# A change to a kernel

A Trainium2 kernel in raw Bass. Each change is traced through the code before it is run; then its result is given, and at the end why.

## The inputs

From the reference program:

~~~python
kernel_name = 'mk_xattn_ffn_d1_seqx_r4_0d354f'
~~~

The reference program's inputs, by name, type and shape:

~~~text
x: float32 [4, 512, 256]
ctx_1024: float32 [4, 512, 256]
mask_Bx1x1xS2_ff0: float32 [4, 1, 1, 512]
L0_xattn_W_Q: float32 [16, 256, 64]
L0_xattn_W_K: float32 [16, 256, 64]
L0_xattn_W_V: float32 [16, 256, 64]
L0_xattn_W_O: float32 [16, 64, 256]
L0_xattn_b_Q: float32 [16, 64]
L0_xattn_b_K: float32 [16, 64]
L0_xattn_b_V: float32 [16, 64]
L0_xattn_b_O: float32 [256]
L0_ffn_shared_w1: float32 [512, 256]
L0_ffn_shared_w2: float32 [256, 512]
L0_ffn_expert_w1: float32 [8, 512, 256]
L0_ffn_expert_w2: float32 [8, 256, 512]
L0_ffn_router_w: float32 [8, 256]
L0_ffn_ln_gamma: float32 [256]
L0_ffn_ln_beta: float32 [256]
~~~

## The kernel

This version passes the check below. Parts that the changes do not touch are left out, as marked.

~~~python
from contextlib import ExitStack
import concourse.bass as bass
from concourse import mybir
F32 = mybir.dt.float32
F32R = mybir.dt.float32r
BF16 = mybir.dt.bfloat16
U32 = mybir.dt.uint32
I32 = mybir.dt.int32
ALU = mybir.AluOpType
ACT = mybir.ActivationFunctionType
AX = mybir.AxisListType
P = 128
B, S, D = 4, 512, 256
T = B * S
NT = T // P
KT = D // P
H, DH = 16, 64
HP = H // 2
HQ = HP // 2
QT = S // P
F = 512
FT = F // P
NE = 8
# ... lines 24 to 38 left out
def attention(nc, ap, zt):
    with ExitStack() as ctx:
        def sb(name, shape, dt=F32):
            return ctx.enter_context(nc.sbuf_tensor(name, shape, dt))
        xh, xl = sb("xh", [P, KT, T], F32R), sb("xl", [P, KT, T], F32R)
# ... lines 44 to 47 left out
def attention_seen_keys(nc, x, ctx_t, mask, wkq, wv, bkq_d, ident_d, zt, xh, xl, lowest, future):
    ctx = ExitStack()
    with ctx:
        def sb(name, shape, dt=F32):
            return ctx.enter_context(nc.sbuf_tensor(name, shape, dt))
        def sem(name):
            return ctx.enter_context(nc.semaphore(name))
        ch, cl = sb("ch", [P, KT, T], F32R), sb("cl", [P, KT, T], F32R)
# ... lines 56 to 68 left out
        wkq_raw, wv_raw = sb("wkq_raw", [P, 2, 2, KT, P]), sb("wv_raw", [P, KT, 2 * P])
        wkq_h, wkq_l = sb("wkq_h", [P, 2, 2, KT, P], F32R), sb("wkq_l", [P, 2, 2, KT, P], F32R)
        wv_h, wv_l = sb("wv_h", [P, KT, 2 * P], F32R), sb("wv_l", [P, KT, 2 * P], F32R)
        bias = sb("bias", [P, HP, 2])
# ... lines 73 to 80 left out
        with nc.sbuf_tensor("xin", [P, B, QT, D], F32) as xin, nc.sbuf_tensor("cin", [P, 2, KT, S], F32) as cin:
# ... lines 82 to 201 left out
        def _(pool):
# ... lines 203 to 231 left out
            def diagonals(first, end):
                for i in range(QT):
                    pool.wait_ge(s_tile, first * QT + i + 1)
                    dg = madd[:, first:end, S_OFF[i] + P * i:S_OFF[i] + P * (i + 1)]
                    pool.tensor_tensor(dg, dg, ignore[:].rearrange("p (o n) -> p o n", o=1).to_broadcast([P, end - first, P]), ALU.add).then_inc(s_tab, 1)
# ... lines 237 to 246 left out
            def probs(turn, u, s):
                n = 2 * u + s
                pool.wait_ge(s_rc, at(turn, s_rc, n + 1))
                for i in range(QT):
                    e = sc[:, n % NSB, S_OFF[i]:S_OFF[i] + S_W[i]]
                    pool.tensor_tensor(e, e, rc[:, n % NSB, i:i + 1].to_broadcast([P, S_W[i]]), ALU.mult).then_inc(s_nrm, 1)
# ... lines 253 to 294 left out
        def _(pe):
            pe.wait_ge(s_const, 32)
            def normal_rows(b):
# ... lines 298 to 300 left out
                for kt in range(KT):
                    for t in range(QT):
                        last = pe.transpose(tps[:, kt, t * P:(t + 1) * P], xin[:, b, t, kt * P:(kt + 1) * P], ident[:])
                last.then_inc(s_xt, 1)
            def project(turn, which, u):
# ... lines 306 to 322 left out
                if which == V_:
                    for m in range(2):
                        t = 2 * c + m
                        tokens = slice(b * S + t * P, b * S + (t + 1) * P)
                        terms = [(a_[:, kt, tokens], w_[:, kt, :]) for kt in range(KT)
# ... lines 328 to 330 left out
                else:
                    high_in, low_in = (ch, cl) if which == K_ else (xh, xl)
                    tokens = slice(b * S, (b + 1) * S)
                    terms = [(w_[:, c, which, kt, :], a_[:, kt, tokens]) for kt in range(KT)
# ... lines 335 to 357 left out
            def transposes(turn, u, s, m):
# ... lines 359 to 363 left out
                before = (m + 1) % 3
                pe.wait_ge(s_pl[before], at(turn, s_pl[before], n + (m == 2)))
# ... lines 366 to 428 left out
        def _(act):
# ... lines 430 to 435 left out
            def mask_tiles(first, end):
                act.wait_ge(s_later if first else s_mask, 16)
                for i in range(QT):
                    act.activation(madd[:, first:end, S_OFF[i]:S_OFF[i] + S_W[i]], maskb[:, first:end, 0:S_W[i]], ACT.Copy, scale=W8).then_inc(s_tile, 1)
# ... lines 440 to 451 left out
            def exps(turn, u, s, i):
# ... lines 453 to 456 left out
                last = act.activation(e, e, ACT.Exp, bias=nm[:, n % NSB, i:i + 1], scale=SCALE,
# ... lines 458 to 536 left out
        def _(dve):
# ... lines 538 to 575 left out
            def masked_max(turn, u, s, i):
# ... lines 577 to 584 left out
                last = dve.tensor_tensor_reduce(out=sc[:, n % NSB, S_OFF[i]:S_OFF[i] + S_W[i]],
                                         in0=sps[:, where, col:col + S_W[i]],
                                         in1=madd[:, b, S_OFF[i]:S_OFF[i] + S_W[i]],
                                         scale=1.0, scalar=-3.0e38, op0=ALU.add, op1=ALU.max,
# ... lines 589 to 689 left out
def attention_all_keys(nc, ap, zt, xh, xl, lowest, future):
    ctx = ExitStack()
    with ctx:
        def sb(name, shape, dt=F32):
            return ctx.enter_context(nc.sbuf_tensor(name, shape, dt))
        def sem(name):
            return ctx.enter_context(nc.semaphore(name))
        ident, ones = sb("ident_a", [P, P]), sb("ones_a", [P, P])
        seen, ignore = sb("seen_a", [P, P]), sb("ignore_a", [P, P])
        bias = sb("bias_a", [P, HP, 2])
# ... lines 700 to 704 left out
        w = sb("w_a", [P, 3, KT, P])
        c = sb("c_a", [P, KT, S])
# ... lines 707 to 717 left out
        nps = ctx.enter_context(nc.psum_tensor("nps_a", [P, 1], F32))
# ... lines 719 to 726 left out
        def loops(eng, turn):
            eng.wait_ge(a_again, 1)
            n = eng.value_load(again[0:1, 0:1], min_val=0, max_val=1)
            with eng.If(n > 0):
                with eng.Fori(0, HP) as hp:
# ... lines 732 to 758 left out
        def _(pe):
            pe.wait_ge(a_near, 3)
            pe.matmul(nps[:], ones[:], nears[:], start=True, stop=True).then_inc(a_count, 1)
            pe.wait_ge(a_in, 32)
            def turn(hp, b, at):
                pe.wait_ge(a_ld, at(a_ld, 48))
                for which, parts in ((0, (c,)), (1, (xh, xl)), (2, (c,))):
                    terms = [(kt, v_) for kt in range(KT) for v_ in parts]
                    for g, (kt, v_) in enumerate(terms):
                        rhs = v_[:, kt, :] if v_ is c else \
                            v_[:].bitcast(F32).rearrange("p k (b n) -> p k b n", b=B)[:, kt, b]
                        last = pe.matmul(pps[:, which, :], w[:, which, kt, :], rhs, start=(g == 0), stop=(g == len(terms) - 1))
# ... lines 771 to 789 left out
        def _(act):
            def turn(hp, b, at):
                for g in range(len(UNITS)):
                    act.wait_ge(a_nm, at(a_nm, g + 1))
                    act.activation(sc[:], sc[:], ACT.Exp, bias=nm[:], scale=SCALE, accum_out=rs[:]).then_inc(a_exp, 1)
            loops(act, turn)
        @block.vector
        def _(dve):
            dve.memset(ones[:], 1.0).then_inc(a_near, 1)
# ... lines 799 to 803 left out
            dve.tensor_scalar(nears[:], nps[:], 1.0, None, ALU.min).then_inc(a_near, 1)
# ... lines 805 to 845 left out
NB = NT + NE - 1
NP = NT // 2
NHALF = 2 * (NE + 1)
W1 = KT * F
SIZES = (FT, KT)
ROWS = FT + KT
def feed_forward(nc, ap, zt, rows_in, rows_out, scales, out):
    ctx = ExitStack()
    with ctx:
        def sb(name, shape, dt=F32):
            return ctx.enter_context(nc.sbuf_tensor(name, shape, dt))
        def ps(name):
            return ctx.enter_context(nc.psum_tensor(name, [P, 2, 512], F32))
        def sem(name):
            return ctx.enter_context(nc.semaphore(name))
        def over(pieces):
            held = ExitStack()
            with held:
                return [held.enter_context(nc.sbuf_tensor(name, shape, dt)) for name, shape, dt in pieces]
# ... lines 865 to 871 stand in the diff
        NW = 6
        ww, zero = over([("ww", [P, NW, W1], F32), ("zero", [P, D], F32)])
        s12 = sb("s12", [P, NE + 1, F + D])
# ... lines 875 to 880 stand in the diff
        below = sb("below", [P, 2, W1], BF16)
        rows = sb("rows", [P, 3, D])
        wr, wrh, wrl = sb("wr", [P, KT, NE]), sb("wrh", [P, KT, NE], F32R), sb("wrl", [P, KT, NE], F32R)
        bv = sb("bv", [P, HP])
# ... lines 885 to 890 stand in the diff
        size_rows = sb("size_rows", [P, P])
        stats = sb("stats2", [P, 2, 2, 6])
        mv = sb("mv2", [P, 2, 2, 2])
        ve, rstd = sb("ve2", [P, 2, 2]), sb("rstd2", [P, 2, 2])
        neg_half = sb("neg_half2", [P, 2])
        numbers = sb("numbers", [P, NB])
# ... lines 897 to 903 stand in the diff
        first = sb("first", [P, NE])
        end = sb("end", [P, NE])
        pairs = sb("pairs", [P, NE, NE])
        pos = sb("pos", [P, NT, NE])
        fslot, slot = sb("fslot", [P, NT]), sb("slot", [P, NT], U32)
        ended = sb("ended", [P, NB, NE])
        ends_before = sb("ends_before", [P, NB])
        fexp = sb("fexp", [P, NB])
# ... lines 912 to 918 stand in the diff
        r_abs, r_size, r_below, r_sign, r_tern, r_wt, r_ev = (sem(n) for n in ("r_abs", "r_size", "r_below", "r_sign", "r_tern", "r_wt", "r_ev"))
        r_s12 = sem("r_s12")
        r_o, r_res, r_ve, r_pow, r_h = (sem(n) for n in ("r_o", "r_res", "r_ve", "r_pow", "r_h"))
        r_ht, r_hh, r_hl, r_log, r_link, r_e, r_ez, r_hot, r_cnt, r_slot = (sem(n) for n in (
            "r_ht", "r_hh", "r_hl", "r_log", "r_link", "r_e", "r_ez", "r_hot", "r_cnt", "r_slot"))
        g_f, g_s, g_h, g_l, g_y, g_sc, g_add = (sem(n) for n in ("g_f", "g_s", "g_h", "g_l", "g_y", "g_sc", "g_add"))
        f_ld, f_st = [sem("f_ld0"), sem("f_ld1")], [sem("f_st0"), sem("f_st1")]
        f_ht, f_hh, f_hl, f_f, f_z, f_silu, f_gt, f_gh, f_gl, f_y, f_yb = (sem(n) for n in (
# ... lines 927 to 936 stand in the diff
        REST = range(LEAD.stop + UN * BODY, NB + 2)
        assert NB == 23 and REST.start + 3 < NB
        def after(eng, s, n):
            j, m = n
            if not isinstance(j, int) or UN * j + m >= 0:
                eng.wait_ge(s, j * UN + (m + 1))
        def after_dma(eng, s, n):
            j, m = n
            if not isinstance(j, int) or UN * j + m >= 0:
                eng.wait_ge(s[m % 2], j * (16 * UN // 2) + 16 * (m // 2 + 1))
# ... lines 947 to 977 left out
        def _(sp):
            zv = zt.rearrange("h p (c q) -> c p h q", q=2 * P)
            xv = ap["x"].rearrange("(t p) d -> p t d", p=P)
            def heads_in(p):
                if p > 1:
                    sp.wait_ge(r_o, 2 * p - 2)
                sp.dma_start(zs[:, p % 2], zv[p]).then_inc(r_z[p % 2], 16)
# ... lines 985 to 988 left out
            for d, s in ((wo, "wo"), (bv, "bv"), (rows, "rows")):
# ... lines 990 to 1005 left out
            weights_in(NHALF - 1)
            sp.wait_ge(r_gp, 1)
            sp.dma_start(rows_in.rearrange("(n p) d -> p n d", p=P),
                         zero[:].rearrange("p (o d) -> p o d", o=1).to_broadcast([P, NB, D])).then_inc(r_fill, 16)
            sp.wait_ge(r_ev, 2 * SIZED_AFTER + 1)
            sp.dma_start(scales, size_rows[0:ROWS * (NE + 1), :]).then_inc(r_s12, 16)
            sp.wait_ge(r_s12, 16)
            sp.wait_ge(r_tern, NHALF)
            sp.wait_ge(r_fill, 16)
            sp.dma_start(s12[:].rearrange("p e n -> p (e n)"),
                         scales.rearrange("(o a) n -> o (a n)", o=1).to_broadcast([P, (NE + 1) * (F + D)])).then_inc(r_s12, 16)
            def step(i):
# ... lines 1018 to 1022 left out
                if there(n):
                    if isinstance(n[0], int) and n[1] == 0:
                        sp.wait_ge(f_sct, 16 * NT)
# ... lines 1026 to 1031 left out
            sp.wait_ge(f_out, 16 * B)
        @block.gpsimd
        def _(pool):
            pool.memset(zero[:], 0.0).then_inc(r_gp, 1)
            pool.memset(neg_half[:], -0.5).then_inc(r_gp, 1)
            pool.memset(ones[:], 1.0).then_inc(r_gp, 1)
            pool.iota(numbers[:], pattern=[[1, NB]], base=0, channel_multiplier=0,
                      allow_small_or_imprecise_dtypes=True).then_inc(r_gp, 1)
            pool.wait_ge(r_gp, 4)
            pool.affine_select(out=before[:], in_=ones[:], compare_op=ALU.is_gt, fill=0.0, base=0,
# ... lines 1042 to 1047 stand in the diff
            def below_minus(k):
                if k % 2 == 0:
                    return
                n, w = SIZES[k % 2], W1 // SIZES[k % 2]
                pool.wait_ge(r_size, 2 * k + 2)
                pool.wait_ge(r_w[k % NW], 16 * (k // NW + 1))
                if k > 1:
                    pool.wait_ge(r_tern, k - 1)
                for j in range(n):
                    last = pool.tensor_scalar(below[:, k % 2, j * w:(j + 1) * w], ww[:, k % NW, j * w:(j + 1) * w], -1.0, half_size[:, k, j:j + 1],
# ... lines 1058 to 1072 left out
            for t in range(NT):
# ... lines 1074 to 1079 left out
            below_minus(NHALF - 1)
            pool.wait_ge(r_fill, 16)
            pool.wait_ge(r_slot, 1)
            for t in range(NT):
# ... lines 1084 to 1086 left out
            for t in range(NT):
                pool.indirect_dma_start(yrt[:, t, :], None, rows_out, bass.IndirectOffsetOnAxis(ap=slot[:, t:t + 1], axis=0)).then_inc(f_rt[t // QT], 16)
        @block.tensor
        def _(pe):
            pieces = [0]
            def project(t):
                pe.wait_ge(r_z[t // 2 % 2], 16 * (t // 4 + 1))
                if t > 1:
                    pe.wait_ge(r_res, t - 1)
                for g in range(HP):
                    last = pe.matmul(aps[:, t % 2, 0:D], zs[:, t // 2 % 2, g, t % 2 * P:(t % 2 + 1) * P], wo[:, g, :], start=(g == 0), stop=(g == HP - 1))
                last.then_inc(r_o, 1)
            def turned(p):
# ... lines 1100 to 1106 stand in the diff
                last.then_inc(r_ht, 1)
            def logits(p):
                pe.wait_ge(r_hl, p + 1)
# ... lines 1110 to 1115 stand in the diff
                    for g, (kt, (v, w)) in enumerate((kt, vw) for kt in range(KT) for vw in terms):
                        last = pe.matmul(rps[:, q, t, :], v[:, b, kt, cols], w[:, kt, :], start=(g == 0), stop=(g == 2 * len(terms) - 1))
                last.then_inc(r_log, 1)
# ... lines 1119 to 1126 stand in the diff
                pe.wait_ge(r_tern, k + 1)
                if k == 0:
                    pe.wait_ge(r_id, 17)
                for x in range(2):
                    c = pieces[0]
                    pieces[0] += 1
                    if c > 1:
                        pe.wait_ge(r_ev, c - 1)
                    if k % 2 == 0:
                        blocks = [j * D + x * P for j in range(FT)]
                    else:
                        blocks = [i * F + ft * P for ft in (2 * x, 2 * x + 1) for i in range(KT)]
                    for n, col in enumerate(blocks):
                        last = pe.matmul(cps[:, c % 2, n * P:(n + 1) * P], tern[:, k, col:col + P], identb[:], start=True, stop=True)
                    last.then_inc(r_wt, 1)
            def size_columns():
                pe.wait_ge(r_size, 2 * NHALF)
                c = pieces[0]
                pieces[0] += 1
                pe.wait_ge(r_ev, c - 1)
# ... lines 1147 to 1166 stand in the diff
            pe.wait_ge(r_in, 48)
            pe.wait_ge(r_bv, 1)
            for g in range(HP):
                last = pe.matmul(cps[:, 0, 0:D], bvw[:, g, :], wo[:, g, :], start=(g == 0), stop=(g == HP - 1))
            last.then_inc(r_bo, 1)
            for t in range(NT):
# ... lines 1173 to 1215 stand in the diff
                    k = n[1] % 2
                    after_dma(pe, f_ld, n)
                    after(pe, f_hl, i(0))
                    for kt in range(KT):
                        last = pe.transpose(bps[:, k, kt * P:(kt + 1) * P], hb[:, k, kt * P:(kt + 1) * P], ident[:])
                    last.then_inc(f_ht, 1)
                n = i(1)
                if there(n):
                    k = n[1] % 2
                    e = block_expert(n)
                    after(pe, f_hl, n)
                    after(pe, f_z, i(-1))
                    parts = [(v, kt) for kt in range(KT) for v in (hh, hl)]
                    for v, kt in parts:
                        last = pe.matmul(dps[:, k, :], v[:, k, kt, :], t1[:, bass.ds(e, 1), kt, :].rearrange("p o n -> p (o n)"),
                                         start=((v, kt) == parts[0]), stop=((v, kt) == parts[-1]))
                    last.then_inc(f_f, 1)
                n = i(0)
                if there(n):
# ... lines 1235 to 1237 left out
                    for j in range(FT):
# ... lines 1239 to 1241 left out
                if there(n):
# ... lines 1243 to 1246 left out
                    parts = [(v, j) for j in range(FT) for v in (gh, gl)]
                    for v, j in parts:
                        last = pe.matmul(aps[:, k, 0:D], v[:, k, j, :], t2[:, bass.ds(e, 1), j, :].rearrange("p o n -> p (o n)"),
                                         start=((v, j) == parts[0]), stop=((v, j) == parts[-1]))
                    last.then_inc(f_y, 1)
            pe.wait_ge(r_ev, 2 * NHALF + 1)
            pe.wait_ge(g_s, EARLY * FT)
            pe.wait_ge(g_sc, EARLY * QT)
# ... lines 1255 to 1257 left out
            for b in range(EARLY, B):
                for j in range(FT):
                    shared_in(b, j)
                for t in range(QT):
                    shared_out(b, t)
        @block.scalar
        def _(act):
            pieces = [0]
            def sizes(k):
                n, w = SIZES[k % 2], W1 // SIZES[k % 2]
                act.wait_ge(r_w[k % NW], 16 * (k // NW + 1))
                if k:
                    act.wait_ge(r_abs, k)
                for j in range(n):
                    last = act.activation(absolute[:, j * w:(j + 1) * w], ww[:, k % NW, j * w:(j + 1) * w], ACT.Abs, accum_out=sized[:, k, j:j + 1])
                last.then_inc(r_abs, 1)
            def signs(k):
                n, w = SIZES[k % 2], W1 // SIZES[k % 2]
# ... lines 1276 to 1281 left out
            def h_high(p):
                act.wait_ge(r_ht, p + 1)
                b, q = p // 2, p % 2
                act.activation(hsh[:, b, :, q * 2 * P:(q + 1) * 2 * P], bps[:, p % 2, :].rearrange("p (k n) -> p k n", k=KT), ACT.Copy).then_inc(r_hh, 1)
            def router_exp(b):
                act.wait_ge(r_e, b + 1)
                act.activation(small[:, b % 2, 1], small[:, b % 2, 0], ACT.Exp).then_inc(r_ez, 1)
            def turned(k):
                e = k // 2
                for x in range(2):
                    c = pieces[0]
                    pieces[0] += 1
                    act.wait_ge(r_wt, c + 1)
                    dst = t1[:, e, x, :] if k % 2 == 0 else t2[:, e, 2 * x:2 * x + 2, :].rearrange("p t n -> p (t n)")
                    act.activation(dst, cps[:, c % 2, :], ACT.Copy).then_inc(r_ev, 1)
            def size_columns():
                c = pieces[0]
                pieces[0] += 1
                act.wait_ge(r_wt, c + 1)
                act.activation(size_rows[0:ROWS * (NE + 1), :], cps[0:ROWS * (NE + 1), c % 2, 0:P], ACT.Copy).then_inc(r_ev, 1)
            def shared_act(b, j):
                i = b * FT + j
# ... lines 1304 to 1310 stand in the diff
                act.activation(uh[:, j, :], uf[:, i % 2], ACT.Copy).then_inc(g_h, 1)
            for k in range(3):
                sizes(k)
            signs(0)
            for t in range(NT):
                if t % 2 and t >= 3:
# ... lines 1317 to 1351 stand in the diff
                    k = n[1] % 2
                    after(act, f_ht, n)
                    after(act, f_f, i(0))
                    act.activation(hh[:, k].rearrange("p t n -> p (t n)"), bps[:, k, 0:D], ACT.Copy).then_inc(f_hh, 1)
                n = i(0)
                if there(n):
                    k = n[1] % 2
                    after(act, f_gt, n)
                    after(act, f_y, i(-2))
                    act.activation(gh[:, k].rearrange("p t n -> p (t n)"), cps[:, k, :], ACT.Copy).then_inc(f_gh, 1)
                n = i(1)
                if there(n):
# ... lines 1364 to 1366 left out
                    act.activation(gf[:, k], zf[:, k], ACT.Silu).then_inc(f_silu, 1)
            schedule(act, step)
            for b in range(EARLY, B):
                for j in range(FT):
                    shared_act(b, j)
        @block.vector
        def _(dve):
# ... lines 1374 to 1378 left out
            def residual(t):
# ... lines 1380 to 1383 left out
                dve.tensor_tensor(x2[:, t], aps[:, k, 0:D], x2[:, t], ALU.add).then_inc(r_res, 1)
                dve.wait_ge(r_res, t + 1)
# ... lines 1386 to 1389 left out
            def normal(p):
                dve.wait_ge(r_pow, p + 1)
                for k in range(2):
                    t = 2 * p + k
                    dve.scalar_tensor_tensor(out=h[:, t], in0=x2[:, t], scalar=mv[:, p % 2, k, 0:1], in1=rows[:, 1, :],
                                             op0=ALU.subtract, op1=ALU.mult).then_inc(r_link, 1)
                links[0] += 2
                for k in range(2):
                    t = 2 * p + k
                    dve.wait_ge(r_link, links[0] - 1 + k)
                    last = dve.scalar_tensor_tensor(out=h[:, t], in0=h[:, t], scalar=rstd[:, p % 2, k:k + 1], in1=rows[:, 2, :],
                                                    op0=ALU.mult, op1=ALU.add)
                last.then_inc(r_h, 1)
            def h_low(p):
                dve.wait_ge(r_hh, p + 1)
                b, q = p // 2, p % 2
                dve.tensor_tensor(hsl[:, b, :, q * 2 * P:(q + 1) * 2 * P], bps[:, p % 2, :].rearrange("p (k n) -> p k n", k=KT),
                                  hsh[:, b, :, q * 2 * P:(q + 1) * 2 * P].bitcast(F32), ALU.subtract).then_inc(r_hl, 1)
            def sizes(k):
                n, w = SIZES[k % 2], W1 // SIZES[k % 2]
                dve.wait_ge(r_abs, k + 1)
                at_col = ROWS * (k // 2) + (FT if k % 2 else 0)
                dve.tensor_scalar(half_size[:, k, 0:n], sized[:, k, 0:n], 0.5 / w, 0.5e-5, ALU.mult, ALU.max).then_inc(r_size, 1)
                dve.tensor_scalar(size[:, at_col:at_col + n], sized[:, k, 0:n], 1.0 / w, 1e-5, ALU.mult, ALU.max).then_inc(r_size, 1)
            def ternary(k):
                n, w = SIZES[k % 2], W1 // SIZES[k % 2]
                dve.wait_ge(r_size, 2 * k + 2)
                if k % 2:
                    dve.wait_ge(r_below, k // 2 + 1)
                else:
                    dve.wait_ge(r_sign, k // 2 + 1)
                for j in range(n):
                    last = dve.scalar_tensor_tensor(out=tern[:, k, j * w:(j + 1) * w], in0=ww[:, k % NW, j * w:(j + 1) * w], scalar=half_size[:, k, j:j + 1],
                                                    in1=below[:, k % 2, j * w:(j + 1) * w], op0=ALU.is_gt, op1=ALU.subtract if k % 2 else ALU.min)
                last.then_inc(r_tern, 1)
            def wide(v):
                return v.rearrange("p (t o) -> p t o", o=1).to_broadcast([P, QT, NE])
            def choice(b):
                m, e, less, cand = (small[:, b % 2, n] for n in range(4))
                mx, es, ix = (tiny[:, b % 2, n] for n in range(3))
                iota = numbers[:, 0:NE].rearrange("p (o n) -> p o n", o=1).to_broadcast([P, QT, NE])
                four = "p (a t) e -> p a t e"
                mxw = mx.rearrange("p (a t o) -> p a t o", a=2, o=1).to_broadcast([P, 2, 2, NE])
                dve.wait_ge(r_log, 2 * b + 2)
                link(dve.tensor_reduce(mx.rearrange("p (a t) -> p a t", a=2), rps, AX.X, ALU.max))
                link(dve.tensor_tensor(less.rearrange(four, a=2), rps, mxw, ALU.is_lt))
                dve.tensor_tensor(m.rearrange(four, a=2), rps, mxw, ALU.subtract).then_inc(r_e, 1)
                link(dve.scalar_tensor_tensor(out=cand, in0=less, scalar=float(NE), in1=iota, op0=ALU.mult, op1=ALU.add))
                link(dve.tensor_reduce(ix, cand, AX.X, ALU.min))
                dve.tensor_tensor(hot[:, b * QT:(b + 1) * QT], iota, wide(ix), ALU.is_equal).then_inc(r_hot, 1)
            def chance(b):
                e = small[:, b % 2, 1]
                es, em, pr = (tiny[:, b % 2, n] for n in (1, 3, 4))
                dve.wait_ge(r_ez, b + 1)
                dve.tensor_reduce(em, e, AX.X, ALU.max).then_inc(r_link, 1)
                dve.tensor_reduce(es, e, AX.X, ALU.add).then_inc(r_link, 1)
                links[0] += 2
                dve.wait_ge(r_link, links[0])
                link(dve.reciprocal(pr, es))
                link(dve.tensor_tensor(prob[:, b * QT:(b + 1) * QT], pr, em, ALU.mult))
            def shared_low(b, j):
                i = b * FT + j
                dve.wait_ge(g_h, i + 1)
                dve.tensor_tensor(ul[:, j, :], uf[:, i % 2], uh[:, j, :].bitcast(F32), ALU.subtract).then_inc(g_l, 1)
            def shared_add(b, t):
                i = b * QT + t
                dve.wait_ge(g_y, i + 1)
                if i == 0:
                    dve.wait_ge(r_s12, 32)
                if i > 1:
                    dve.wait_ge(g_add, i - 1)
                dve.tensor_tensor(ysb[:, i % 2], aps[:, i % 2, 0:D], s12[:, 0, F:], ALU.mult).then_inc(g_sc, 1)
                dve.wait_ge(g_sc, i + 1)
                dve.tensor_tensor(x2[:, i], x2[:, i], ysb[:, i % 2], ALU.add).then_inc(g_add, 1)
            dve.wait_ge(r_in, 48)
# ... lines 1465 to 1492 stand in the diff
                                          scalar=float(P), in1=counts.rearrange("p (n o) -> p n o", o=1).to_broadcast([P, NE, NT]),
                                          op0=ALU.mult, op1=ALU.is_lt))
            link(dve.tensor_reduce(taken[:], filled[:], AX.X, ALU.add))
            link(dve.tensor_tensor(pairs[:], earlier[:], taken[:].rearrange("p (o n) -> p o n", o=1).to_broadcast([P, NE, NE]), ALU.mult))
            link(dve.tensor_reduce(first[:], pairs[:], AX.X, ALU.add))
            link(dve.scalar_tensor_tensor(out=pos[:], in0=first[:].rearrange("p (o n) -> p o n", o=1).to_broadcast([P, NT, NE]),
                                          scalar=float(P), in1=nps[:, 0:NT, :], op0=ALU.mult, op1=ALU.add))
            link(dve.tensor_tensor(pos[:], pos[:], hot[:], ALU.mult))
            link(dve.tensor_reduce(fslot[:], pos[:], AX.X, ALU.add))
            dve.tensor_copy(slot[:], fslot[:]).then_inc(r_slot, 1)
            link(dve.tensor_tensor(end[:], first[:], taken[:], ALU.add))
            link(dve.tensor_tensor(ended[:], numbers[:].rearrange("p (n o) -> p n o", o=1).to_broadcast([P, NB, NE]),
                                   end[:].rearrange("p (o n) -> p o n", o=1).to_broadcast([P, NB, NE]), ALU.is_ge))
            link(dve.tensor_reduce(ends_before[:], ended[:], AX.X, ALU.add))
            link(dve.tensor_scalar(fexp[:], ends_before[:], 1.0, float(NE), ALU.add, ALU.min))
# ... lines 1508 to 1522 stand in the diff
                    k = n[1] % 2
                    after(dve, f_hh, n)
                    dve.tensor_tensor(hl[:, k].rearrange("p t n -> p (t n)"), bps[:, k, 0:D],
                                      hh[:, k].bitcast(F32).rearrange("p t n -> p (t n)"), ALU.subtract).then_inc(f_hl, 1)
                n = i(1)
                if there(n):
                    k = n[1] % 2
                    e = block_expert(n)
                    after(dve, f_f, n)
                    after(dve, f_silu, i(-1))
                    dve.tensor_tensor(zf[:, k], dps[:, k, :], s12[:, bass.ds(e, 1), 0:F].rearrange("p o n -> p (o n)"), ALU.mult).then_inc(f_z, 1)
# ... lines 1534 to 1540 left out
                if there(n):
                    k = n[1] % 2
                    e = block_expert(n)
                    after(dve, f_y, n)
                    after_dma(dve, f_st, i(-3))
                    dve.tensor_tensor(yb[:, k], aps[:, k, 0:D], s12[:, bass.ds(e, 1), F:].rearrange("p o n -> p (o n)"), ALU.mult).then_inc(f_yb, 1)
            def routed_add(t):
                if t % QT == 0:
                    dve.wait_ge(f_rt[t // QT], 16 * QT)
                dve.wait_ge(g_add, t + 1)
                dve.scalar_tensor_tensor(out=x2[:, t, :], in0=yrt[:, t], scalar=prob[:, t:t + 1], in1=x2[:, t, :],
                                         op0=ALU.mult, op1=ALU.add).then_inc(f_sum, 1)
# ... lines 1553 to 1570 stand in the diff
    import concourse.bacc as _bacc
    from concourse import mybir as _mybir
    from concourse.bass_utils import run_bass_kernel_spmd as _run
    a = {k: _np.asarray(v) for k, v in inputs.items()}
    c = _np.ascontiguousarray
    wkqv = _np.stack([a[f"L0_xattn_W_{n}"] for n in "KQV"])
    wkqv = wkqv.reshape(3, HP, 2, KT, P, DH).transpose(1, 4, 0, 3, 2, 5)
    bkq = _np.stack([a[f"L0_xattn_b_{n}"] for n in "KQ"]).reshape(2, HP, P).transpose(2, 1, 0)
    ffn = "L0_ffn_"
    w1 = _np.concatenate([a[ffn + "shared_w1"][None], a[ffn + "expert_w1"]]).reshape(NE + 1, FT, P, D).transpose(0, 2, 1, 3)
    w2 = _np.concatenate([a[ffn + "shared_w2"][None], a[ffn + "expert_w2"]]).reshape(NE + 1, KT, P, F).transpose(0, 2, 1, 3)
    arrays = {
        "x": c(a["x"].reshape(T, D)),
        "ctx_t": c(a["ctx_1024"].reshape(T, KT, P).transpose(2, 1, 0)),
        "mask": c(_np.broadcast_to(a["mask_Bx1x1xS2_ff0"].reshape(B, 1, S), (B, P, S))),
        "wkqv": c(wkqv.reshape(HP, P, 3, KT, P)),
        "wkq": c(wkqv[:, :, 0:2].reshape(HQ, 2, P, 2, KT, P).transpose(0, 2, 1, 3, 4, 5)),
        "wv": c(wkqv[:, :, 2].reshape(HQ, 2, P, KT, P).transpose(0, 2, 3, 1, 4).reshape(HQ, P, KT, 2 * P)),
        "bkq": c(bkq),
        "bv": c(a["L0_xattn_b_V"].reshape(HP, P).T),
        "ident": _np.eye(P, dtype=_np.float32),
        "wo": c(a["L0_xattn_W_O"].reshape(HP, P, D).transpose(1, 0, 2)),
        "rows": c(_np.broadcast_to(_np.stack([a["L0_xattn_b_O"], a[ffn + "ln_gamma"], a[ffn + "ln_beta"]]), (P, 3, D))),
        "w": c(_np.stack([w1.reshape(NE + 1, P, W1), w2.reshape(NE + 1, P, W1)], axis=1).reshape(NHALF, P, W1)),
        "wr": c(a[ffn + "router_w"].reshape(NE, KT, P).transpose(2, 1, 0)),
# ... lines 1596 to 1598 left out
    out = nc.dram_tensor("out", (T, D), _mybir.dt.float32, kind="ExternalOutput").ap()
    zt = nc.dram_tensor("zt", (HP, P, T), _mybir.dt.float32, kind="Internal").ap()
    attention(nc, ap, zt)
    rows_in, rows_out = (nc.dram_tensor(n, (NB * P, D), _mybir.dt.float32, kind="Internal").ap() for n in ("rows_in", "rows_out"))
# ... lines 1603 to 1605 left out
    return _np.asarray(r.results[0]["out"]).reshape(B, S, D)
~~~

## The check

Each version is built for the chip and then run in the instruction-level simulator with its race detector on. The run must end, and the outputs must be finite and agree with the reference within bounds. A version can fail by a data race, a semaphore race, a deadlock, NaN or inf, wrong values, a read of memory that it has not written, or a refusal by the build. The simulator fills memory that was never written with NaN and refuses most reads of bytes that still belong to an earlier tile.

## Change 1, to the kernel above

~~~diff
--- before.py
+++ after.py
@@ -865,7 +865,7 @@
         x2 = sb("x2", [P, NT, D])
         yrt, = over([("yrt", [P, NT, D], F32)])
         h = sb("h", [P, NT, D])
-        wo, zs, absolute = over([("wo", [P, HP, D], F32), ("zs", [P, 2, HP, 2 * P], F32), ("absolute", [P, W1], F32)])
+        wo = over([("t1_first", [P, NE - 1, KT, F], F32), ("wo", [P, HP, D], F32)])[1]
         t1 = sb("t1", [P, NE + 1, KT, F], F32R)
         tern, = over([("tern", [P, NHALF, W1], BF16)])
         t2 = sb("t2", [P, NE + 1, FT, D], F32R)
@@ -875,6 +875,7 @@
         hsh, hsl = sb("hsh", [P, B, KT, S], F32R), sb("hsl", [P, B, KT, S], F32R)
         hh, hl, zf, gf, gh, gl = over([("hh", [P, 2, KT, P], F32R), ("hl", [P, 2, KT, P], F32R), ("zf", [P, 2, F], F32), ("gf", [P, 2, F], F32),
                                        ("gh", [P, 2, FT, P], F32R), ("gl", [P, 2, FT, P], F32R)])
+        zs, absolute = over([("zs", [P, 2, HP, 2 * P], F32), ("absolute", [P, W1], F32)])
         uh, ul = sb("uh", [P, FT, S], F32R), sb("ul", [P, FT, S], F32R)
         uf, ysb = sb("uf", [P, 2, S]), sb("ysb", [P, 2, D])
         hb, yb = sb("hb", [P, 2, D]), sb("yb", [P, 2, D])
@@ -885,6 +886,7 @@
         ident, identb = sb("ident2", [P, P]), sb("identb", [P, P], BF16)
         bvw = h[:, 0:HP * P // D].rearrange("p t d -> p (t d)").rearrange("p (g n) -> p g n", n=P)
         ones, before = sb("ones", [P, P]), sb("before", [P, P])
+        onesb, beforeb = sb("onesb", [P, P], BF16), sb("beforeb", [P, P], BF16)
         sized = sb("sized", [P, NHALF, FT])
         size = sb("size", [P, ROWS * (NE + 1)])
         half_size = sb("half_size", [P, NHALF, FT])
@@ -897,7 +899,7 @@
         earlier = sb("earlier", [P, NE, NE])
         small = sb("small", [P, 2, 4, QT, NE])
         tiny = sb("tiny", [P, 2, 5, QT])
-        hot = sb("hot", [P, NT, NE])
+        hot = sb("hot", [P, NT, NE], BF16)
         prob = sb("prob", [P, NT])
         filled = sb("filled", [P, NE, NT])
         taken = sb("taken", [P, NE])
@@ -912,7 +914,7 @@
         two, rest = sb("two", [P, NB - 1]), sb("rest", [P, NB - 5])
         six = sb("six", [P, NB - 5], I32)
         aps, bps, cps, dps = ps("aps"), ps("bps"), ps("cps"), ps("dps")
-        rps = bps[:, :, 0:2 * NE].rearrange("p a (t e) -> p a t e", e=NE)
+        rps = dps[:, 0, 0:QT * NE].rearrange("p (a t e) -> p a t e", a=2, e=NE)
         nps = dps[:, 1, 0:(NT + 1) * NE].rearrange("p (t e) -> p t e", e=NE)
         r_in, r_wr, r_x, r_z, r_w = sem("r_in"), sem("r_wr"), [sem("r_x0"), sem("r_x1")], [sem("r_z0"), sem("r_z1")], [sem(f"r_w{k}") for k in range(NW)]
         r_gp, r_bv, r_bo, r_xb, r_fill, r_id = (sem(n) for n in ("r_gp", "r_bv", "r_bo", "r_xb", "r_fill", "r_id"))
@@ -927,10 +929,10 @@
             "f_ht", "f_hh", "f_hl", "f_f", "f_z", "f_silu", "f_gt", "f_gh", "f_gl", "f_y", "f_yb"))
         f_sct, f_sum, f_out = sem("f_sct"), sem("f_sum"), sem("f_out")
         f_rt = [sem(f"f_rt{k}") for k in range(B)]
-        EARLY = 2
-        SIZED_AFTER = 8
+        EARLY = 3
+        SIZED_AFTER = NHALF
         def shared_bank(b, j):
-            return j % 2 if b >= EARLY else 0
+            return (aps, bps, bps, dps)[b][:, j % 2, :]
         UN = 4
         LEAD = range(-4, 4)
         BODY = 3
@@ -1042,6 +1044,9 @@
                                pattern=[[1, P]], channel_multiplier=-1).then_inc(r_gp, 1)
             pool.affine_select(out=earlier[:], in_=ones[:, 0:NE * NE].rearrange("p (a b) -> p a b", a=NE), compare_op=ALU.is_gt, fill=0.0, base=0,
                                pattern=[[1, NE], [-1, NE]], channel_multiplier=0).then_inc(r_gp, 1)
+            pool.tensor_copy(onesb[:], ones[:]).then_inc(r_gp, 1)
+            pool.wait_ge(r_gp, 6)
+            pool.tensor_copy(beforeb[:], before[:]).then_inc(r_gp, 1)
             def bias_rows(first, end):
                 pool.wait_ge(r_x[first // QT > 0], 16)
                 pool.tensor_tensor(x2[:, first:end], x2[:, first:end], rows[:, 0:1, :].to_broadcast([P, end - first, D]), ALU.add).then_inc(r_xb, 1)
@@ -1100,7 +1105,6 @@
                 pe.wait_ge(r_h, p + 1)
                 if p > 1:
                     pe.wait_ge(r_hl, p - 1)
-                    pe.wait_ge(r_e, p // 2)
                 for kt in range(KT):
                     for t in range(2):
                         last = pe.transpose(bps[:, p % 2, (2 * kt + t) * P:(2 * kt + t + 1) * P], h[:, 2 * p + t, kt * P:(kt + 1) * P], ident[:])
@@ -1110,6 +1114,8 @@
                 if p == 0:
                     pe.wait_ge(r_wr, 18)
                 b, q = p // 2, p % 2
+                if b and q == 0:
+                    pe.wait_ge(r_e, b)
                 for t in range(2):
                     cols = slice((2 * q + t) * P, (2 * q + t + 1) * P)
                     terms = [(hsh, wrh), (hsh, wrl), (hsl, wrh)]
@@ -1119,8 +1125,8 @@
             def counted(b):
                 pe.wait_ge(r_hot, b + 1)
                 for t in range(b * QT, (b + 1) * QT):
-                    pe.matmul(nps[:, t, :], before[:], hot[:, t, :], start=(t == 0), stop=False, skip_group_check=True)
-                    last = pe.matmul(nps[:, t + 1:, :], ones[:], hot[:, t:t + 1, :].to_broadcast([P, NT - t, NE]), start=False, stop=(t == NT - 1),
+                    pe.matmul(nps[:, t, :], beforeb[:], hot[:, t, :], start=(t == 0), stop=False, skip_group_check=True)
+                    last = pe.matmul(nps[:, t + 1:, :], onesb[:], hot[:, t:t + 1, :].to_broadcast([P, NT - t, NE]), start=False, stop=(t == NT - 1),
                                      skip_group_check=True)
                 last.then_inc(r_cnt, 1)
             def weights(k):
@@ -1147,20 +1153,19 @@
                 pe.transpose(cps[0:ROWS * (NE + 1), c % 2, 0:P], size[:], ident[:]).then_inc(r_wt, 1)
             def shared_in(b, j):
                 i = b * FT + j
-                if i == 0:
+                if b == 0 and j < 2:
                     pe.wait_ge(r_ev, 4)
-                if i > 0:
-                    pe.wait_ge(g_s, i - (b >= EARLY))
+                    pe.wait_ge(r_res, NT - 1 + j)
+                if i > 1:
+                    pe.wait_ge(g_s, i - 1)
                 for g, (kt, v) in enumerate((kt, v) for kt in range(KT) for v in (hsh, hsl)):
-                    last = pe.matmul(dps[:, shared_bank(b, j), :], t1[:, 0, kt, j * P:(j + 1) * P], v[:, b, kt, :], start=(g == 0), stop=(g == 3))
+                    last = pe.matmul(shared_bank(b, j), t1[:, 0, kt, j * P:(j + 1) * P], v[:, b, kt, :], start=(g == 0), stop=(g == 3))
                 last.then_inc(g_f, 1)
             def shared_out(b, t):
                 i = b * QT + t
                 pe.wait_ge(g_l, (b + 1) * FT)
                 if i > 1:
                     pe.wait_ge(g_sc, i - 1)
-                if i == 0:
-                    pe.wait_ge(r_res, NT)
                 for g, (j, v) in enumerate((j, v) for j in range(FT) for v in (uh, ul)):
                     last = pe.matmul(aps[:, i % 2, 0:D], v[:, j, t * P:(t + 1) * P], t2[:, 0, j, :], start=(g == 0), stop=(g == 2 * FT - 1))
                 last.then_inc(g_y, 1)
@@ -1173,43 +1178,37 @@
                 project(t)
                 if t == 3:
                     pe.wait_ge(r_id, 16)
+                if t % 2 and t >= 5:
+                    logits((t - 5) // 2)
                 if t % 2 and t >= 3:
                     turned((t - 3) // 2)
-                if t % 2 == 0 and t >= 4:
-                    logits((t - 4) // 2)
-                if t in (8, 12):
+                if t in (10, 14):
                     counted(t // 4 - 2)
-            weights(0)
+                if t >= 2:
+                    weights(t - 2)
+            weights(14)
             logits(6)
-            for k in range(1, 5):
-                weights(k)
+            shared_in(0, 0)
             turned(7)
+            shared_in(0, 1)
+            weights(15)
+            logits(7)
             counted(2)
-            weights(5)
-            logits(7)
-            weights(6)
-            weights(7)
+            weights(16)
             counted(3)
-            shared_in(0, 0)
+            shared_in(0, 2)
+            weights(17)
+            shared_in(0, 3)
             size_columns()
-            weights(8)
-            shared_in(0, 1)
-            weights(9)
-            weights(10)
-            shared_in(0, 2)
-            weights(11)
-            weights(12)
-            shared_in(0, 3)
-            weights(13)
-            weights(14)
-            for t in range(QT):
-                shared_out(0, t)
-                if t < 3:
-                    weights(15 + t)
-            for j in range(FT):
-                shared_in(1, j)
-            for t in range(QT):
-                shared_out(1, t)
+            for b in range(EARLY):
+                if b + 1 < EARLY:
+                    shared_in(b + 1, 0)
+                    shared_in(b + 1, 1)
+                for t in range(QT):
+                    shared_out(b, t)
+                if b + 1 < EARLY:
+                    shared_in(b + 1, 2)
+                    shared_in(b + 1, 3)
             def step(i, block_expert):
                 n = i(2)
                 if there(n):
@@ -1304,7 +1303,7 @@
                 act.wait_ge(g_f, i + 1)
                 if i > 1:
                     act.wait_ge(g_l, i - 1)
-                act.activation(uf[:, i % 2], dps[:, shared_bank(b, j), :], ACT.Silu, scale=size[:, j:j + 1]).then_inc(g_s, 1)
+                act.activation(uf[:, i % 2], shared_bank(b, j), ACT.Silu, scale=size[:, j:j + 1]).then_inc(g_s, 1)
                 act.wait_ge(g_s, i + 1)
                 if b:
                     act.wait_ge(g_y, b * QT)
@@ -1317,35 +1316,27 @@
                     h_high((t - 3) // 2)
                 if t + 3 < NHALF:
                     sizes(t + 3)
+                if t >= 2:
+                    turned(t - 2)
                 if t % 2:
                     signs(t + 1)
-                if t in (7, 11):
-                    router_exp((t - 7) // 4)
-            act.wait_ge(r_abs, NHALF)
-            turned(0)
+                if t in (8, 12):
+                    router_exp(t // 4 - 2)
+            turned(14)
+            shared_act(0, 0)
+            h_high(7)
+            shared_act(0, 1)
+            turned(15)
             router_exp(2)
-            for k in range(1, 5):
-                turned(k)
-            h_high(7)
-            for k in (5, 6, 7):
-                turned(k)
-            shared_act(0, 0)
+            turned(16)
+            shared_act(0, 2)
+            turned(17)
+            shared_act(0, 3)
             size_columns()
             router_exp(3)
-            turned(8)
-            shared_act(0, 1)
-            turned(9)
-            turned(10)
-            shared_act(0, 2)
-            turned(11)
-            turned(12)
-            shared_act(0, 3)
-            turned(13)
-            turned(14)
-            for k in range(15, NHALF):
-                turned(k)
-            for j in range(FT):
-                shared_act(1, j)
+            for b in range(1, EARLY):
+                for j in range(FT):
+                    shared_act(b, j)
             def step(i):
                 n = i(2)
                 if there(n):
@@ -1465,28 +1456,33 @@
             dve.tensor_copy(bvw, bv[:].rearrange("p (h o) -> p h o", o=1).to_broadcast([P, HP, P])).then_inc(r_bv, 1)
             dve.wait_ge(r_bo, 1)
             dve.tensor_tensor(rows[:, 0, :], rows[:, 0, :], cps[:, 0, 0:D], ALU.add).then_inc(r_bv, 1)
-            dve.wait_ge(r_gp, 6)
+            dve.wait_ge(r_gp, 8)
             sizes(0)
             for t in range(NT):
                 residual(t)
                 if t % 2:
                     variances(t // 2)
-                if t % 4 == 3 and t > 4:
-                    choice(t // 4 - 1)
+                if t in (8, 12):
+                    choice(t // 4 - 2)
                 sizes(t + 1)
-                ternary(t)
-                if t % 2:
+                if t < NT - 1:
+                    ternary(t)
+                if t % 2 and t < NT - 1:
                     normal(t // 2)
                 if t % 2 and t >= 3:
                     h_low((t - 3) // 2)
-                if t % 4 == 0 and t > 4:
+                if t in (10, 14):
                     chance(t // 4 - 2)
+            normal(7)
             sizes(NHALF - 1)
+            ternary(NT - 1)
+            shared_low(0, 0)
+            h_low(7)
+            choice(2)
             ternary(NHALF - 2)
-            chance(2)
-            h_low(7)
             choice(3)
             ternary(NHALF - 1)
+            shared_low(0, 1)
             dve.wait_ge(r_cnt, B)
             counts = nps[:, NT, :]
             link(dve.scalar_tensor_tensor(out=filled[:], in0=numbers[:, 0:NT].rearrange("p (o n) -> p o n", o=1).to_broadcast([P, NE, NT]),
@@ -1508,15 +1504,19 @@
             link(dve.scalar_tensor_tensor(out=two[:], in0=fexp[:, 1:], scalar=16.0, in1=fexp[:, 0:NB - 1], op0=ALU.mult, op1=ALU.add))
             link(dve.scalar_tensor_tensor(out=rest[:], in0=two[:, 4:], scalar=256.0, in1=two[:, 2:NB - 3], op0=ALU.mult, op1=ALU.add))
             dve.scalar_tensor_tensor(out=six[:], in0=rest[:], scalar=256.0, in1=two[:, 0:NB - 5], op0=ALU.mult, op1=ALU.add).then_inc(r_slot, 1)
-            for j in range(FT):
-                shared_low(0, j)
+            shared_low(0, 2)
+            shared_low(0, 3)
+            chance(2)
             chance(3)
-            for t in range(QT):
-                shared_add(0, t)
-            for j in range(FT):
-                shared_low(1, j)
-            for t in range(QT):
-                shared_add(1, t)
+            for b in range(EARLY):
+                if b + 1 < EARLY:
+                    shared_low(b + 1, 0)
+                    shared_low(b + 1, 1)
+                for t in range(QT):
+                    shared_add(b, t)
+                if b + 1 < EARLY:
+                    shared_low(b + 1, 2)
+                    shared_low(b + 1, 3)
             def step(i, block_expert):
                 n = i(2)
                 if there(n):
@@ -1553,18 +1553,10 @@
             dve.wait_ge(r_s12, 32)
             schedule(dve, step, True)
             for j in range(FT):
-                shared_low(2, j)
-            for t in range(QT):
-                shared_add(2, t)
-            for t in range(QT):
-                routed_add(t)
-            for j in range(FT):
                 shared_low(3, j)
             for t in range(QT):
-                routed_add(QT + t)
-            for t in range(QT):
                 shared_add(3, t)
-            for t in range(2 * QT, NT):
+            for t in range(NT):
                 routed_add(t)
 def kernel(**inputs):
     import numpy as _np
~~~

### Trace

1. Hunks in order.
- `wo` moves to sit behind `t1_first` (7 experts) inside `t1`; `zs, absolute` move to the spot of `hh..gl`, which is also the spot of `uh, ul, uf`.
- New bf16 `onesb`, `beforeb`; `hot` becomes bf16.
- `rps` moves from two `bps` banks to `dps` bank 0; `nps` stays in `dps` bank 1.
- `EARLY` 2 to 3, `SIZED_AFTER` 8 to 18, `shared_bank` now picks aps, bps, bps, dps.
- Pool: two casts, `r_gp` total 8.
- PE: `turned` loses its `r_e` wait, `logits` gains one, `counted` goes to bf16, `shared_in` and `shared_out` change waits, and the issue order is new.
- ACT: `turned(t-2)` enters the loop, `wait_ge(r_abs, NHALF)` goes, new order.
- DVE: new places for `choice`, `chance`, `shared_low`, `shared_add`; the tail handles only b=3 before all `routed_add`.

2. `wo` in `t1`. One expert of `t1` is 2*512*4 = 4096 B, so `wo` starts at 28672 B and its 8*256*4 = 8192 B end at 36864 B, covering experts 7 and 8. Who writes these first? ACT `turned(14)` writes `t1[:, 7]`, after `r_wt` 29 from `weights(14)`. That is issued on PE after `project(15)`, and matmuls complete in program order, so the last read of `wo` is over. The in-loop `turned(13)` is odd and writes `t2[6]`. No overlap in time.

3. `zs` is 2*8*256*4 = 16384 B, and `uh` plus `ul` are 8192 each. `absolute` (4096 B) lies exactly on `uf`. Can `shared_act(0, 0)` write `uf` while `sizes(17)` still writes `absolute`, now that `act.wait_ge(r_abs, NHALF)` is gone? The first waits `g_f` 1, from `shared_in(0, 0)` on PE, which sits behind `weights(14)`. There c=29 waits `r_ev` 28, the second piece of `turned(13)`, behind `sizes(17)` (t=14) on the ACT strict FIFO. The printed code already counts on ACT completing in order, since only the last of the `sizes` activations increments. Ordered through PE.

4. Pool casts. `onesb` follows `wait_ge(r_gp, 4)`, so `ones` is there. `beforeb` follows `wait_ge(r_gp, 6)`: memsets 3, iota 4, `before` 5, `earlier` 6. DVE waits 8 before anything that leads to `r_hot`, and `counted` waits on `r_hot`. Both matmul operands are bf16, values 0 and 1 are exact, and PSUM adds in fp32. Legal and right.

5. `rps` in one bank. `logits(2b)` and `logits(2b+1)` run complete groups one after another; the Trainium skill's page on PSUM says a starting matmul clears bits, not data, over the bank, so finished columns keep their sums. `nps` is in the other bank and keeps its open group. The bank must not be written while `choice(b-1)` reads it: `if b and q == 0: pe.wait_ge(r_e, b)`. `r_e` rises at the third op of `choice`, its last read of `rps`. That guards the data; whether every such wait can be met depends on the DVE order.

6. Loop trips for progress. PE t=7: `logits(1)`, giving `r_log` 2. DVE t=8: `choice(0)` waits 2, then `r_e` 1. PE t=9: `logits(2)` waits `r_e` 1, met. PE t=10: `counted(0)` waits `r_hot` 1, met. PE t=11: `logits(3)`. DVE t=12: `choice(1)`, `r_e` 2. PE t=13: `logits(4)`, b=2, waits `r_e` 2, met. PE t=15: `logits(5)`, `turned(6)`, `weights(13)` with `r_tern` 14. The loop body drains.

7. After the loop. PE issues:
`weights(14)`, `logits(6)`, `shared_in(0, 0)`, `turned(7)`.
`weights(14)` needs `r_tern` 15, given by `ternary(14)` at DVE t=14. `logits(6)` has p=6, so b=3, q=0: it waits `r_hl` 7, which `h_low(6)` at DVE t=15 supplies, and `r_e` 3. Only `choice` increments `r_e`, and the loop has run `choice(0)` and `choice(1)`. So `choice(2)` must run.
DVE after the loop: `normal(7)`, `sizes(17)`, `ternary(15)`, `shared_low(0, 0)`, `h_low(7)`, `choice(2)`.
`shared_low(0, 0)` has i=0 and waits `g_h` 1. That is `shared_act(0, 0)` on ACT, which waits `g_f` 1, the increment of `shared_in(0, 0)`. PE issues that one behind `logits(6)`.

8. Is there a way out of that ring? `g_h` is raised only in `shared_act`, `g_f` only in `shared_in`, `r_e` only in `choice`. Each of the three queues runs its waits in program order. PE holds at `r_e` = 2 < 3, ACT at `g_f` = 0 (after `turned(14)`), DVE at `g_h` = 0. A closed cycle, whatever the timing.

9. Remaining places: the shared loop. DVE for b=0 puts `shared_low(1, 0)` before `shared_add(0, t)`. It waits `g_h` 5. ACT `shared_act(1, 0)` waits `g_y` 4 before the write of `uh`. PE `shared_out(0, 2)` waits `g_sc` 1, raised only in `shared_add(0, 0)`, behind `shared_low(1, 0)` on DVE. So `g_y` stops at 2: a second ring, which would stand even without the first.

10. PSUM banks of the shared expert. `shared_in(0, 0)` in aps bank 0 waits `r_res` 15 and `(0, 1)` waits 16, after the DVE reads of projections 14 and 15. `shared_in(0, 2)` waits `g_s` 1. `shared_out(0, 0)` waits `g_l` 4, so all four Silu reads of aps are over. `shared_in(1, 0)` in bps follows `logits(7)`, which waited `r_hl` 8. `shared_in(2, 0)` waits `g_s` 7. No collision.

11. The tail: `g_s` 12 and `g_sc` 12 match `EARLY` 3. `routed_add(t)` waits `g_add` t+1, at most 16, and all 16 adds precede it. Lines 1255 to 1257 are left out; nothing here rests on them.

12. Weighing: no race or bad operand shows in the printed lines before the stop. The ring of step 7 is certain on every schedule and met first: PE in `logits(6)`, DVE in `shared_low(0, 0)`, ACT in `shared_act(0, 0)`. The ring of step 9 would follow. The forecast is a deadlock.

Verdict before the run: it deadlocks (chance of passing: 2 in 100).

### Result

The version deadlocked.

~~~text
DeadlockException: Deadlock detected!
simulate(): machine quiescent with 48 timeline(s) still parked — deadlock:
  core 0 I-10555: parked on SemWait { wait: SyncWait { sync_type: semaphore, id: 226, ant_name: Some("g_f"), wait_mode: sem_ge_imm, wait_value: Some(1), wait_reg: None }, receive_overhead_ns: 8 }
  core 0 I-11193: parked on SemWait { wait: SyncWait { sync_type: semaphore, id: 228, ant_name: Some("g_h"), wait_mode: sem_ge_imm, wait_value: Some(1), wait_reg: None }, receive_overhead_ns: 7 }
[cut]
~~~

## Trying a fix

Steps 7 and 9 found both rings. The message's `g_f` 1 is ACT's wait and `g_h` 1 is DVE's; the cut part likely holds PE's `r_e` 3. `choice(2)` must precede `shared_low(0, 0)`, and the `shared_add(b, t)` calls must precede the next batch's `shared_low`.

~~~diff
--- before.py
+++ after.py
@@ -1477,7 +1477,7 @@
             sizes(NHALF - 1)
             ternary(NT - 1)
+            choice(2)
             shared_low(0, 0)
             h_low(7)
-            choice(2)
             ternary(NHALF - 2)
             choice(3)
@@ -1510,10 +1510,9 @@
             chance(3)
             for b in range(EARLY):
+                for t in range(QT):
+                    shared_add(b, t)
                 if b + 1 < EARLY:
                     shared_low(b + 1, 0)
                     shared_low(b + 1, 1)
-                for t in range(QT):
-                    shared_add(b, t)
-                if b + 1 < EARLY:
                     shared_low(b + 1, 2)
                     shared_low(b + 1, 3)
~~~

`choice(2)` needs only `r_log` 6, given by `logits(5)` inside the loop, so `r_e` 3 frees `logits(6)`. Each `shared_add(b, t)` needs only outputs whose `g_sc` waits earlier additions meet, so `g_y` reaches 4 before DVE waits for the next batch. The counts and the alternating buffers are unchanged. A race over reused memory, or a wait in a left-out line, is the remaining risk; a pass is likely. Chance of passing: 84 in 100.

The patched version passed the check.

The run confirms that the two reorderings together end the deadlock and pass the check; neither hunk ran alone, and the patched version was not run on a chip. It cures the fault. It gives up starting the next batch's `shared_low` before the additions. Two phrases are too strong: "must precede" fails for `shared_add(b, 2)` and `(b, 3)`, since `g_y` 4 needs `g_sc` 2, and "needs only outputs" omits `dve.wait_ge(r_s12, 32)`. "Must precede" is too strong for `choice(2)` as well: moving both `shared_in(0, 0)` and `turned(7)` before `logits(6)` on PE could break the first ring.

## Why change 1 failed

The deciding rule comes from the code: each queue takes its waits in program order, and each awaited increment sits behind the next queue's wait. In the first passing kernel `choice(2)` ran inside the DVE loop at t=15, every `shared_low` came after `choice(3)`, and the additions of batch 0 came before `shared_low(1, 0)`.

A chip would hang too: the debugging page of the Trainium skill lists unsatisfiable semaphore waits as a cause of hangs. That was not run.

The trace in hindsight. The forecast of a deadlock was right. Steps 7 and 8 decided it, and they hold. Step 9's second ring recounts correctly, but no run reached it, and the patched version does not have it. The buffer and bank findings of steps 2 to 5 and 10 concern lines the repair keeps, and the passing run is consistent with them.

To carry over. When work of a later phase is interleaved into the tail of an earlier one on several in-order queues, take each moved wait and follow its increment through the other queues' printed order until it ends at something already issued or returns to the start. Do this again for each wait added in the same change, here the `r_e` wait in `logits`.
